# A change to a kernel

A Trainium2 kernel in raw Bass. Each change is traced through the code before it is run; then its result is given, and at the end why.

## The inputs

From the reference program:

~~~python
kernel_name = 'mk_adj_preln_d4_adj_r2_0abb9e'
~~~

The reference program's inputs, by name, type and shape:

~~~text
x: float32 [2048, 128]
adj: float32 [2048, 2048]
L0_gnn_W: float32 [128, 128]
L0_gnn_b: float32 [128]
L1_gnn_W1: float32 [64, 128]
L1_gnn_W2: float32 [64, 64]
L1_gnn_W3: float32 [64, 128]
L1_gnn_U1: float32 [2, 128, 128]
L1_gnn_U2: float32 [2, 128, 128]
L1_gnn_ln_g: float32 [128]
L1_gnn_ln_b: float32 [128]
L2_gnn_W: float32 [128, 128]
L3_gnn_weight: float32 [128, 128]
L3_gnn_bias: float32 [128]
~~~

## The kernel

This version passes the check below. Parts that the changes do not touch are left out, as marked.

~~~python
from contextlib import ExitStack, contextmanager
import numpy as np
import concourse.bass as bass
from concourse import mybir
ALU = mybir.AluOpType
ACT = mybir.ActivationFunctionType
AX = mybir.AxisListType
F32 = mybir.dt.float32
I32 = mybir.dt.int32
U8 = mybir.dt.uint8
P = 128
N = 2048
NT = N // P
DA = 64
BK = 512
G = BK // P
NB = NT // G
# ... lines 18 to 30 left out
UNIT = 2 * P
UNITS = N // UNIT
# ... lines 33 to 40 left out
MAXNORM = float(np.float32(1.0 - 1e-5))
CLIP = float(np.float32(1.0 - 1e-7))
ATANH_MAXNORM = 0.5 * float(np.log((1.0 + MAXNORM) / (1.0 - MAXNORM)))
TINY = 1e-15
W1T, W3T, W2T, U1T, U2T, L2WT, L3WT = 0, 1, 2, 3, 5, 7, 8
B0, LNG, LNB, B3 = 0, 1, 2, 3
class Steps:
    def __init__(self, eng, sem):
        self.eng, self.sem, self.base, self.n = eng, sem, 0, 0
    def put(self, ins):
        ins.then_inc(self.sem, 1)
        self.n += 1
    def wait(self, back=0):
        self.eng.wait_ge(self.sem, self.base + self.n - back)
# ... lines 55 to 61 left out
    def loop(self, i, trips, each):
        at = self.base + self.n
        self.base, self.n = at + i * each, 0
        yield
        assert self.n == each, (self.n, each)
        self.base, self.n = at + trips * each, 0
def over(ap, shape):
    return ap.unsqueeze(2).to_broadcast(shape)
def gnn_kernel(nc, x, adj, W0, b0, W1, W2, W3, U1, U2, ln_g, ln_b, L2W, L3W, b3, out):
    x_rows = x.rearrange("(t p) c -> p t c", p=P)
    out_rows = out.rearrange("(t p) c -> p t c", p=P)
# ... lines 73 to 80 left out
    with ExitStack() as ctx:
        def sb(name, shape, dt=F32):
            return ctx.enter_context(nc.sbuf_tensor(name, shape, dt))
        def sem(name):
            return ctx.enter_context(nc.semaphore(name))
        AT = sb("AT", [P, UNITS, NT, UNIT])
        row = AT[:, :, :, :].rearrange("p u j c -> p (u j c)").rearrange("p (r n) -> p r n", n=N)
        EA = sb("EA", [P, G, N])
        EB = row[:, 0:G, :]
        K = sb("K", [P, NT, P])
        hr = sb("hr", [P, NT, P])
        R = sb("R", [P, NT, P])
        XT = sb("XT", [P, N])
        XR = XT[:, :].rearrange("p (t c) -> p t c", c=P)
        keys = K[0:DA, :, :].rearrange("p t c -> p (t c)")
        ST = [sb(f"ST{i}", [P, BK]) for i in range(2)]
        T = sb("T", [P, G, P])
        WT = sb("WT", [P, 9, P])
        BC = sb("BC", [P, 4, P])
# ... lines 100 to 103 left out
        act_junk = [row[:, 8, 3 * BK:4 * BK].bitcast(U8), BC[:, :, :].rearrange("p m c -> p (m c)").bitcast(U8)]
        slab = AT[:, 2, :, :]
# ... lines 106 to 120 left out
        M = EA[:, 2, :].rearrange("p (t c) -> p t c", c=P)
# ... lines 122 to 124 left out
        U = EA[:, 0, :].rearrange("p (t c) -> p t c", c=P)
# ... lines 126 to 133 left out
        ex = sb("ex", [P, 2, 3 * NT])
        sm = sb("sm", [P, 6, G])
        negmax = sb("negmax", [P, 2, G])
        mxv = sb("mxv", [P, 2])
        Z = sb("Z", [P, 2, G])
# ... lines 139 to 143 left out
        soft, num, den, pa, pb, ahead, seen8, after, f_old = [se[:, m, :] for m in range(9)]
# ... lines 145 to 157 left out
        ne = sb("ne", [P, G])
        bi = sb("bi", [P, 1], I32)
        s4 = sb("s4", [P, 6, G])
        clip = sb("clip", [P, 3])
        fl = sb("fl", [P, 32], I32)
        ft = sb("ft", [P, 32], I32)
# ... lines 164 to 169 stand in the diff
        PS = ctx.enter_context(nc.psum_tensor("PS", [P, 8, BK], F32))
        def bank(b):
            return PS[:, b, :]
        def halves(b):
            return PS[:, b, :].rearrange("p (a c) -> p a c", c=UNIT)
        def rows(b):
            return PS[:, b, :].rearrange("p (k c) -> p k c", c=P)
        names = """in_x in_small ident_ok expo_ok wt_t wt_ok nat_sum at_t at_out pw_in pw_out h_ready h_t h_st
            s_mm s_out nd_ok deg_t deg_s deg_d1 deg_d2 y_ok ps_mm ps_st ps_t ps_u ps_row ps_z z_dma
            sums x1_dma late_in dve_steps act_steps pool_steps k_mm k_out t1_mm t1_out q_mm q_out
            logits_ok negmax_ok exp_ok round_steps kept_ok e_turned e_copied ex_mm ex_ok
# ... lines 181 to 187 stand in the diff
         k_mm, k_out, t1_mm, t1_out, q_mm, q_out, logits_ok, negmax_ok, exp_ok, round_steps,
         kept_ok, e_turned, e_copied, ex_mm, ex_ok, ex_turned, exT_ok, z_mm, z_ok,
# ... lines 190 to 196 stand in the diff
                    "act": (h_st, s_out, ps_st, mx_sb), "dve": (ps_row,)}
        def start_at_one(eng, name):
            for s in one_from[name]:
# ... lines 200 to 205 stand in the diff
            return 2 * ((2 * G - 1) * (gi - gi // NB - 1) + G * m)
        block = ctx.enter_context(nc.Block())
        raw = hr
        small = [(W0s, W0), (BC[:, B0, :], b0.unsqueeze(0).to_broadcast([P, P])), (raw[0:DA, 0, :], W1),
                 (raw[0:DA, 1, :], W3), (raw[0:DA, 2, 0:DA], W2), (raw[:, 3, :], U1[0]), (raw[:, 4, :], U1[1]),
                 (raw[:, 5, :], U2[0]), (raw[:, 6, :], U2[1]), (raw[:, 7, :], L2W), (raw[:, 8, :], L3W)]
        def blk_tiles(i):
            return bass.ds(i * G, G)
        @block.sync
        def _(sp):
            start_at_one(sp, "sync")
            for s in range(G):
                sp.dma_start(EA[:, s, :], adj_tiles[:, s, :]).then_inc(nat_in[s], 16)
                if s == 0:
                    sp.dma_start(K[:, :, :], x_rows).then_inc(in_x, 16)
            with sp.Fori(1, NB) as i:
                for s in range(G):
                    sp.wait_ge(at_t, (i * G + s - G + 1) * 4)
                    sp.wait_ge(nat_sum, i * G + s - G + 1)
                    sp.dma_start(EA[:, s, :], adj_tiles[:, bass.ds(i * G + s, 1), :]).then_inc(nat_in[s], 16)
            sp.wait_ge(deg_s, 1)
            sp.dma_start(deg_dram, ST[1][0:NT, 0:P]).then_inc(deg_d1, 16)
            sp.wait_ge(deg_d1, 16)
            sp.wait_ge(at_t, 4 * NT)
            sp.dma_start(EA[:, 3, :], deg_dram.rearrange("t p -> (t p)").unsqueeze(0).to_broadcast([P, N]))\
              .then_inc(deg_d2, 16)
            sp.wait_ge(at_out, 4 * NT + 4)
            with sp.Fori(0, UNITS) as u:
                sp.dma_start(keep_at[:, bass.ds(u, 1), :, :], AT[:, bass.ds(u, 1), :, :]).then_inc(at_saved, 16)
            with sp.Fori(0, NB) as i:
                sp.wait_ge(h_ready, NB + i + 1)
                sp.dma_start(keep_x1[:, blk_tiles(i), :], K[:, blk_tiles(i), :]).then_inc(x1_dma, 16)
            sp.wait_ge(at_saved, 16 * UNITS)
            sp.wait_ge(cs_ok, 1)
            sp.wait_ge(ps_mm, NB)
            for u in range(2 * UNITS + 1):
                if u < 2 * UNITS:
                    c = u % UNITS
                    for h in range(2):
                        if u > 0:
                            sp.wait_ge(un_half, 2 * u + h - 1)
                        sp.dma_start(slab[:, h * HALF:(h + 1) * HALF, :], keep_at[:, c, h * HALF:(h + 1) * HALF, :])\
                          .then_inc(slab_in[h], 16)
                if u > 0:
                    p, c = divmod(u - 1, UNITS)
                    q = (u - 1) % 2
                    sp.wait_ge(un_z, u)
                    sp.dma_start(keep_z[p][:, 2 * c:2 * c + 2, :], T[:, 2 * q:2 * q + 2, :]).then_inc(z_dma, 16)
            sp.wait_ge(z_dma, 2 * UNITS * 16)
            def back(u):
                sp.dma_start(AT[:, u, :, :], keep_at[:, u, :, :]).then_inc(at_back, 16)
            back(2)
            sp.wait_ge(logits_ok, NT)
            sp.dma_start(XR, keep_z[0]).then_inc(late_in, 16)
            sp.wait_ge(exp_ok, 2 * NT)
            sp.wait_ge(x1_dma, 16 * NB)
            sp.dma_start(K[:, :, :], keep_x1).then_inc(late_in, 16)
            sp.wait_ge(kept_ok, 2 * NB - 1)
            sp.dma_start(z2r, keep_z[1]).then_inc(late_in, 16)
            for s in range(G):
                if s == G - 1:
                    sp.wait_ge(z_summed, 1)
                sp.dma_start(EA[:, s, :], adj_tiles[:, s, :]).then_inc(nat_in[s], 16)
            sp.wait_ge(kept_ok, 2 * NB)
            for n, src in ((1, ln_g), (2, ln_b), (3, b3)):
                sp.dma_start(BC[:, n, :], src.unsqueeze(0).to_broadcast([P, P])).then_inc(bc_dma, 16)
            for u in (0, 1, 5):
                back(u)
            sp.wait_ge(z_ok, 2 * NT)
            for u in (3, 4, 6, 7):
                back(u)
            with sp.Fori(1, NB) as i:
# ... lines 278 to 286 stand in the diff
            pool.memset(ident[:, :], 0.0).then_inc(pool_steps, 1)
            pool.wait_ge(pool_steps, 1)
            pool.affine_select(out=ident[:, :], in_=ident[:, :], compare_op=ALU.not_equal, fill=1.0, base=0,
                               pattern=[[-1, P]], channel_multiplier=1).then_inc(ident_ok, 1)
            pool.memset(ex[:, 0, :], -0.5).then_inc(expo_ok, 1)
            pool.memset(ex[:, 1, :], 0.5).then_inc(expo_ok, 1)
            pool.wait_ge(ident_ok, 1)
            pool.wait_ge(expo_ok, 2)
            def power(dst, src, e, n, count):
                pool.wait_ge(pw_in, count)
                pool.tensor_tensor(dst, src, ex[:, e, 0:n], ALU.pow).then_inc(pw_out, 1)
            with pool.Fori(0, NB) as i:
                power(sm[:, 3, :], sm[:, 2, :], 0, G, i + 1)
            n = NB
            power(Dn[:, :], rs[:, :], 0, NT, n + 1)
            power(ndr[:, :], nd[:, :], 0, NT, n + 2)
            n += 2
            with pool.Fori(0, NB) as i:
                power(sm[:, 3, :], sm[:, 2, :], 0, G, n + 1 + i)
            n += NB
            power(esc[:, :], cs[:, :], 1, NT, n + 1)
            n += 1
            for gi in range(STEPS * NB):
# ... lines 310 to 312 left out
                pool.tensor_tensor(sZ[:, gi % 2, :], Z[:, gi % 2, :], ex[:, 1, 0:G], ALU.pow).then_inc(root_ok, 1)
                if gi == 2 * NB - 1:
                    pool.wait_ge(late_in, 3 * 16)
                    pool.tensor_tensor(XR, XR, z2r, ALU.add).then_inc(z_summed, 1)
                    pool.wait_ge(z_summed, 1)
                    pool.tensor_tensor(XR, XR, hr[:, :, :], ALU.add).then_inc(z_summed, 1)
            with pool.Fori(0, NB) as i:
                for q in range(2):
                    power(sm[:, 3 + 2 * q, :], sm[:, 2 + 2 * q, :], 0, G, n + 1 + q + 2 * i)
            n += 2 * NB
# ... lines 323 to 334 stand in the diff
                p = src.shape[0]
                return pe.transpose(dst, src, ident[0:p, 0:p])
            start_at_one(pe, "pe")
            pe.wait_ge(ident_ok, 1)
            with pe.Fori(0, NB) as i:
                for s in range(G):
                    t = i * G + s
                    pe.wait_ge(nat_in[s], 16 * (i + 1))
                    for b in range(4):
                        pe.wait_ge(at_out, 4 * t + b + 1)
                        for k in range(4):
                            j = 4 * b + k
                            tr = turn(bank(4 + b)[:, k * P:(k + 1) * P], EA[:, s, j * P:(j + 1) * P])
                        tr.then_inc(at_t, 1)
                    if s == 2:
                        pe.wait_ge(h_ready, i + 1)
                        pe.wait_ge(h_st, 1 + i)
                        for k in range(4):
                            tr = turn(bank(0)[:, k * P:(k + 1) * P], T[:, k, :])
                        tr.then_inc(h_t, 1)
                    if s == 3:
# ... lines 356 to 358 left out
                        for k in range(4):
                            mm = pe.matmul(bank(1)[:, k * P:(k + 1) * P], ST[0][:, k * P:(k + 1) * P], W0s,
                                           start=True, stop=True)
                        mm.then_inc(s_mm, 1)
            pe.wait_ge(at_out, 4 * NT + 4)
            turn(bank(4)[:, 0:DA], raw[0:DA, 0, :])
            turn(bank(4)[:, P:P + DA], raw[0:DA, 1, :])
            turn(bank(4)[0:DA, 2 * P:2 * P + DA], raw[0:DA, 2, 0:DA])
            turn(bank(4)[:, 3 * P:4 * P], raw[:, 3, :])
            for k in range(4):
                turn(bank(5)[:, k * P:(k + 1) * P], raw[:, 4 + k, :])
            turn(bank(6)[:, 0:P], raw[:, 8, :]).then_inc(wt_t, 1)
            pe.wait_ge(nd_ok, 1)
            turn(bank(2)[0:NT, 0:P], nd[:, :]).then_inc(deg_t, 1)
            def passes(p, left, unit_diagonal):
                def rows_out(b, q):
                    pe.wait_ge(ps_st, 1 + NB * p + b + 1)
                    pe.wait_ge(ps_row, 1 + NB * p + b)
                    for k in range(4):
                        tr = turn(bank(6)[:, k * P:(k + 1) * P], ST[q][:, k * P:(k + 1) * P])
                    tr.then_inc(ps_t, 1)
                for i in range(NB // 2):
                    for q in range(2):
                        b = 2 * i + q
                        pe.wait_ge(ps_st, 1 + NB * p + 2 * i)
                        for j in range(NT):
                            mm = pe.matmul(halves(4 + q), left[:, j, :], AT[:, 2 * b:2 * b + 2, j, :],
                                           start=(j == 0), stop=(j == NT - 1))
                            if unit_diagonal and j == 0:
                                for k in range(4):
                                    pe.matmul(bank(4 + q)[:, k * P:(k + 1) * P],
                                              left[:, 4 * b + k, :],
                                              ident[:, :], start=False, stop=False)
                            if q == 1 and j == 3:
                                rows_out(2 * i, 0)
                        mm.then_inc(ps_mm, 1)
                    rows_out(2 * i + 1, 1)
            def unit_sums(u):
# ... lines 397 to 403 left out
                for j in range(NT):
                    if j % HALF == 0:
                        pe.wait_ge(slab_in[j // HALF], 16 * (u + 1))
                    mm = pe.matmul(bank(6)[:, 2 * P:4 * P], left[:, j, :], slab[:, j, :],
# ... lines 408 to 415 left out
            def unit_rows(u):
# ... lines 417 to 419 left out
                if p == 0:
                    for k in range(2):
                        tr = turn(bank(6)[:, (2 + k) * P:(3 + k) * P], st[:, k * P:(k + 1) * P])
# ... lines 423 to 425 left out
                for k in range(2):
                    mm = pe.matmul(bank(7)[:, (2 + k) * P:(3 + k) * P], st[:, k * P:(k + 1) * P], WT[:, U1T + p, :],
# ... lines 428 to 432 left out
            for b in range(NB):
# ... lines 434 to 438 left out
                for k in range(4):
                    tr = turn(bank(b)[:, k * P:(k + 1) * P], hr[:, 4 * b + k, :])
# ... lines 441 to 459 left out
            def means(step, g):
# ... lines 461 to 465 left out
                for k in range(G):
                    mm = pe.matmul(bank(6)[:, MEANS + G * (gi % 2) + k:MEANS + G * (gi % 2) + k + 1],
                                   ST[1][0:DA, k * P:(k + 1) * P], ksum[0:DA, :], start=True, stop=True)
                mm.then_inc(mean_mm, 1)
            def logits(step, g, k):
# ... lines 471 to 480 left out
                for n in range(4):
                    mm = pe.matmul(bank(half(gi, k) + n), ST[1][0:DA, k * P:(k + 1) * P],
# ... lines 483 to 500 left out
            def projected(step, g, k):
                pe.wait_ge(exT_ok, G * (NB * step + g) + k + 1)
                aT = xaT[:, (G * g + k) * P:(G * g + k + 1) * P] if step == 0 else xa2T[:, k * P:(k + 1) * P]
                mm = pe.matmul(bank(7)[:, P:2 * P], aT, WT[:, U2T + step, :], start=True, stop=(step == 0))
                if step == 1:
                    mm = pe.matmul(bank(7)[:, P:2 * P], ident[:, :], R[:, G * g + k, :], start=False, stop=True)
                mm.then_inc(z_mm, 1)
            def attend(step, g, k, between=None):
# ... lines 509 to 517 left out
                def turns(b):
# ... lines 519 to 523 left out
                    for n in range(4):
                        j = 4 * b + n
                        tr = turn(bank(4 + b % 2)[:, n * P:(n + 1) * P], cands[k][:, j * P:(j + 1) * P])
                    tr.then_inc(e_turned, 1)
                def mults(b):
# ... lines 529 to 532 left out
                    for n in range(4):
                        j = 4 * b + n
                        mm = pe.matmul(bank(6)[:, 0:P], stg[b % 2][:, n * P:(n + 1) * P], left[:, j, :],
# ... lines 536 to 594 left out
            def multiplied(t):
                pe.wait_ge(nat_in[t % G], 16 * (NB + t // G + 1))
                pe.wait_ge(h2_ok, t // G + 1)
                for n in range(4):
                    mm = pe.matmul(bank(n), hr[:, t, :], EA[:, t % G, n * BK:(n + 1) * BK],
                                   start=(t == 0), stop=(t == NT - 1))
                mm.then_inc(m_mm, 1)
            for t in range(NT):
                multiplied(t)
            for n in range(NB):
                pe.wait_ge(m_st, n + 1)
                for k in range(4):
                    tr = turn(bank(4 + n)[:, k * P:(k + 1) * P], ST[n % 2][:, k * P:(k + 1) * P])
                tr.then_inc(m_t, 1)
            pe.wait_ge(y_ok, 2)
            pe.wait_ge(at_back, 16 * UNITS)
            def combined(b, part):
                q = b % 2
                if part == 0:
                    pe.wait_ge(ps_st, 1 + NB + b + 1)
                    pe.wait_ge(ps_row, 1 + NB + b)
                    for k in range(4):
                        tr = turn(bank(6)[:, k * P:(k + 1) * P], ST[q][:, k * P:(k + 1) * P])
                    tr.then_inc(ps_t, 1)
                elif part == 1:
                    pe.wait_ge(xc_ok, b + 1)
                    for k in range(4):
                        tr = turn(bank(7)[:, k * P:(k + 1) * P], T[:, k, :])
                    tr.then_inc(xc_t, 1)
                    pe.wait_ge(xc_st, b + 1)
                    for k in range(4):
                        mm = pe.matmul(bank(0)[:, k * P:(k + 1) * P], xs[:, k * P:(k + 1) * P], WT[:, L2WT, :],
                                       start=True, stop=True)
                    mm.then_inc(xc_mm, 1)
                else:
                    pe.wait_ge(h3_ok, b + 1)
                    for k in range(4):
                        tr = turn(bank(1)[:, k * P:(k + 1) * P], T[:, k, :])
                    tr.then_inc(h3_t, 1)
                    pe.wait_ge(h3_st, b + 1)
                    pe.wait_ge(mx_sb, 1 + b)
                    for k in range(4):
                        mm = pe.matmul(bank(2)[:, k * P:(k + 1) * P], hs[:, k * P:(k + 1) * P], WT[:, L3WT, :],
                                       start=True, stop=True)
                    mm.then_inc(mx_mm, 1)
            for b in range(NB):
                pe.wait_ge(ps_st, 1 + NB + b - 1)
                for j in range(NT):
                    mm = pe.matmul(halves(4 + b % 2), R[:, j, :], AT[:, 2 * b:2 * b + 2, j, :],
                                   start=(j == 0), stop=(j == NT - 1))
                    if b > 0 and j in (1, 5):
                        combined(b - 1, j // 4)
                mm.then_inc(ps_mm, 1)
                if b > 0:
# ... lines 649 to 656 stand in the diff
                act.sem_inc(act_steps, 1)
            def copy(dst, src):
                return act.activation(dst, src, ACT.Copy)
            start_at_one(act, "act")
            act.preload_act_table_set("natural_log_exp_and_others")
            for dst, src in small:
                act.dma_start(dst, src).then_inc(in_small, 16)
            act.sem_inc(at_out, 4)
            with act.Fori(0, NB) as i:
                for s in range(G):
                    t = i * G + s
                    for b in range(4):
                        act.wait_ge(at_t, 4 * t + b + 1)
                        settle()
                        copy(AT[:, bass.ds(2 * i + s // 2, 1), 4 * b:4 * b + 4, s % 2 * P:s % 2 * P + P]
                             .rearrange("p u j c -> p (u j) c"), rows(4 + b)).then_inc(at_out, 1)
                    if s == 2:
                        act.wait_ge(h_t, 1 + i + 1)
                        act.wait_ge(s_mm, 1 + i)
                        copy(ST[0][:, :], bank(0)).then_inc(h_st, 1)
                    if s == 3:
                        act.wait_ge(s_mm, 1 + i + 1)
                        settle()
                        copy(R[:, blk_tiles(i), :], rows(1)).then_inc(s_out, 1)
            act.wait_ge(wt_t, 1)
            copy(WT[:, 0, 0:DA], bank(4)[:, 0:DA]).then_inc(wt_ok, 1)
            copy(WT[:, 1, 0:DA], bank(4)[:, P:P + DA]).then_inc(wt_ok, 1)
            copy(WT[0:DA, 2, 0:DA], bank(4)[0:DA, 2 * P:2 * P + DA]).then_inc(wt_ok, 1)
            copy(WT[:, 3, :], bank(4)[:, 3 * P:4 * P]).then_inc(wt_ok, 1)
            copy(WT[:, 4:8, :], rows(5)).then_inc(wt_ok, 1)
            copy(WT[:, 8, :], bank(6)[:, 0:P]).then_inc(wt_ok, 1)
            act.wait_ge(deg_t, 1)
            copy(ST[1][0:NT, 0:P], bank(2)[0:NT, 0:P]).then_inc(deg_s, 1)
            def block_out(p, i, q, waits):
                b = 2 * i + q
                act.wait_ge(ps_mm, NB * p + b + 1)
                for s, v in waits:
                    act.wait_ge(s, 1 + v + 2 * i)
                copy(ST[q][:, :], bank(4 + q)).then_inc(ps_st, 1)
            act.wait_ge(deg_d1, 16)
            with act.Fori(0, NB // 2) as i:
                for n in range(8):
                    j = 8 * i + n
                    col = AT[:, :, bass.ds(j, 1), :].rearrange("p u j c -> p u (j c)")
                    act.activation(EA[:, n % 2, :].rearrange("p (u c) -> p u c", c=UNIT), col, ACT.Copy, accum_out=cs[:, bass.ds(j, 1)])\
# ... lines 702 to 705 left out
                for q in range(2):
                    block_out(0, i, q, [(ps_t, 0)])
            for b in range(NB):
                act.wait_ge(h_t, 1 + NB + b + 1)
                copy(XT[:, b * BK:(b + 1) * BK], bank(b)).then_inc(h_st, 1)
            def queries(step, g):
                gi = NB * step + g
                act.wait_ge(t1_mm, gi + 1)
                copy(ST[0][0:DA, :], bank(7)[0:DA, :]).then_inc(t1_out, 1)
# ... lines 715 to 741 left out
            def exponential(step, g, k):
# ... lines 743 to 751 left out
                act.activation(E[:, k, :], PS[:, b:b + 4, :].rearrange("p a b -> p (a b)"), ACT.Exp,
                               bias=negmax[:, g % 2, k:k + 1],
                               accum_out=Z[:, g % 2, k:k + 1]).then_inc(exp_ok, 1)
# ... lines 755 to 766 left out
            def sums_below(step, g, m, tiles):
# ... lines 768 to 773 left out
                for k in tiles:
                    for f, func in enumerate((ACT.Relu, ACT.Sign)):
                        if n > 1:
                            act.wait_ge(sum_ok, n - 1)
                        act.activation(act_junk[f], E[:, k, :], func, scale=-1.0, bias=th[:, k:k + 1],
                                       accum_out=below[:, f, k:k + 1]).then_inc(sum_ok, 1)
# ... lines 780 to 807 left out
            for step in range(STEPS):
                if step == 0:
                    act.wait_ge(x1_dma, 16 * NB)
                for n in range(4):
                    act.wait_ge(k_mm, 4 * step + n + 1)
                    act.activation(keys[:, n * BK:(n + 1) * BK], bank(n)[0:DA, :], ACT.Copy,
                                   accum_out=ksum4[0:DA, n:n + 1]).then_inc(k_out, 1)
# ... lines 815 to 853 left out
            for n in range(NB):
# ... lines 855 to 857 left out
                copy(ST[n % 2][:, :], bank(n)).then_inc(m_st, 1)
            act.wait_ge(m_t, NB)
            for b in range(NB + 1):
                if b > 0:
                    c = b - 1
                    act.wait_ge(xc_t, c + 1)
                    act.wait_ge(xc_mm, 1 + c)
                    copy(xs, bank(7)).then_inc(xc_st, 1)
                    act.wait_ge(h3_ok, c + 1)
                    for k in range(G):
                        act.activation(sqj[:, k, :], T[:, k, :], ACT.Square,
                                       accum_out=hy[:, 0, c * G + k:c * G + k + 1])\
                           .then_inc(h3_sq, 1)
                    act.wait_ge(h3_t, 1 + c + 1)
                    act.wait_ge(mx_mm, 1 + c)
                    copy(hs, bank(1)).then_inc(h3_st, 1)
                if b < NB:
                    act.wait_ge(ps_mm, NB + b + 1)
                    act.wait_ge(ps_t, 1 + NB + b - 1)
                    copy(ST[b % 2][:, :], bank(4 + b % 2)).then_inc(ps_st, 1)
                if b > 0:
                    act.wait_ge(mx_mm, 1 + c + 1)
                    act.wait_ge(h3_sq, (c + 1) * G)
                    for k in range(G):
                        act.activation(sqj[:, k, :], rows(2)[:, k, :], ACT.Square,
                                       accum_out=hy[:, 1, c * G + k:c * G + k + 1]).then_inc(mx_sq, 1)
                    copy(M[:, c * G:(c + 1) * G, :], rows(2)).then_inc(mx_sb, 1)
                    act.wait_ge(mx_sq, (c + 1) * G)
            def function(dst, src, f, n, **k):
                act.wait_ge(af_in, n)
                act.activation(dst, src, f, **k).then_inc(af_out, 1)
            def logs(n):
                function(hy[:, 8, :], hy[:, 7, :], ACT.Ln, n, bias=1.0)
                function(hy[:, 9, :], hy[:, 7, :], ACT.Ln, n, scale=-1.0, bias=1.0)
# ... lines 892 to 903 stand in the diff
            GP = [P, G, P]
            def tt(o, x0, x1, op):
                return dve.tensor_tensor(o, x0, x1, op)
            def ts(o, x0, s1, op1, s2=None, op2=None):
                return dve.tensor_scalar(o, x0, s1, s2, op1, op2) if op2 is not None else \
                    dve.tensor_scalar(o, x0, s1, None, op1)
            def stt(o, x0, s, op0, x1, op1, **k):
                return dve.scalar_tensor_tensor(out=o, in0=x0, scalar=s, in1=x1, op0=op0, op1=op1, **k)
            def total(o, x0, op=ALU.add):
                return dve.tensor_reduce(o, x0, AX.X, op)
            def centred(dst, src):
                v.settle()
                v(total(sm[:, 0, :], src))
                v(ts(sm[:, 1, :], sm[:, 0, :], 1.0 / P, ALU.mult))
                v(tt(dst, src, over(sm[:, 1, :], GP), ALU.subtract))
            def variance(c, sq, q=0):
                v(tt(sq, c, c, ALU.mult))
                v(total(sm[:, 0, :], sq))
                ts(sm[:, 2 + 2 * q, :], sm[:, 0, :], 1.0 / P, ALU.mult, LN_EPS, ALU.add).then_inc(pw_in, 1)
            def scaled(c, count, q=0):
                dve.wait_ge(pw_out, count)
                v(tt(c, c, over(sm[:, 3 + 2 * q, :], GP), ALU.mult))
            def normed(src, sq, count):
                centred(T[:, :, :], src)
                variance(T[:, :, :], sq)
                scaled(T[:, :, :], count)
# ... lines 930 to 935 left out
            with dve.Fori(0, NB) as i, v.loop(i, NB, 12):
                for s in range(G):
# ... lines 938 to 940 left out
                    total(nd[:, bass.ds(t, 1)], EA[:, s, :]).then_inc(nat_sum, 1)
                    if s == 0:
                        dve.wait_ge(h_t, 1 + i)
                        centred(T[:, :, :], K[:, blk_tiles(i), :])
                    if s == 1:
                        variance(T[:, :, :], sq_early)
                    if s == 2:
                        scaled(T[:, :, :], i + 1)
                        v(ts(T[:, :, :], T[:, :, :], 0.0, ALU.max))
                        dve.sem_inc(h_ready, 1)
            dve.wait_ge(nat_sum, NT)
            dve.sem_inc(nd_ok, 1)
            v(ts(rs[:, :], nd[:, :], 1.0, ALU.add))
            dve.sem_inc(pw_in, 2)
            v(dve.reciprocal(ri[:, :], rs[:, :]))
            n = NB + 2
            dve.wait_ge(pw_out, n - 1)
            dve.wait_ge(s_out, 1 + NB)
            tt(R[:, :, :], R[:, :, :], over(Dn[:, :], [P, NT, P]), ALU.mult).then_inc(y_ok, 1)
            dve.wait_ge(deg_d2, 16)
            dve.wait_ge(at_out, 4 * NT + 4)
            dve.wait_ge(s_mm, 1 + NB)
# ... lines 963 to 1063 left out
            class Dyn:
# ... lines 1065 to 1067 left out
                def put(self, ins):
                    ins.then_inc(self.sem, 1)
                    self.n += 1
                def wait(self, back=0):
                    dve.wait_ge(self.sem, self.at + (self.n - back))
# ... lines 1073 to 1251 left out
            def masked(w, E):
                for k in range(G):
                    w.put(stt(cands[k], E[:, k, :], s4[:, 0, k:k + 1], ALU.is_ge, E[:, k, :], ALU.mult,
                              accum_out=Sk[:, k:k + 1]))
            def ties(w):
                for k in range(G):
                    w(stt(tied, cands[k], s4[:, 0, k:k + 1], ALU.is_equal, cands[k], ALU.mult,
                          accum_out=Fv[:, k:k + 1]))
                w(ts(s_(3), s_(0), 1.5, ALU.mult))
                w(tt(fl[:, TIE:TIE + G], Fv[:, :], s_(3), ALU.is_gt))
            def cut(E, Tt):
                for k in range(G):
                    load_more(TIE + k)
                    with dve.If(dve.snap(more[0])):
                        c = Dyn(sure_steps, sures, 8)
                        c(stt(tied, cands[k], s4[:, 0, k:k + 1], ALU.is_equal, cands[k], ALU.mult,
                              accum_out=Fv[:, k:k + 1]))
# ... lines 1269 to 1304 left out
            def group(E, gi, left):
# ... lines 1306 to 1367 left out
                v.wait()
                v(ts(Sk[:, :], Sk[:, :], 1e-12, ALU.max))
                dve.reciprocal(rS[:, gi % 2, :], Sk[:, :]).then_inc(kept_ok, 1)
                if left > 0:
# ... lines 1372 to 1374 left out
                    v.wait()
# ... lines 1376 to 1378 left out
            for step in range(STEPS):
                dve.wait_ge(k_out, 4 * (step + 1))
                total(ksum[0:DA, :], ksum4[0:DA, :]).then_inc(ksum_ok, 1)
# ... lines 1382 to 1385 left out
                if step == 0:
                    dve.wait_ge(at_saved, 16 * UNITS)
                    dve.wait_ge(ps_mm, NB)
# ... lines 1389 to 1391 left out
            dve.wait_ge(z_summed, 2)
            dve.wait_ge(bc_dma, 3 * 16)
            dve.wait_ge(z_ok, 2 * NT)
            g_all, b_all = [BC[:, m, :].unsqueeze(1).to_broadcast(GP) for m in (LNG, LNB)]
            sq = [ST[q][:, :].rearrange("p (k c) -> p k c", c=P) for q in range(2)]
            with dve.Fori(0, NB // 2) as i, v.loop(i, NB // 2, 38):
                bt = [blk_tiles(2 * i + q) for q in range(2)]
                for q in range(2):
                    Rb = R[:, bt[q], :]
                    v(tt(Rb, Rb, XR[:, bt[q], :], ALU.add))
                    centred(Rb, Rb)
                    variance(Rb, sq[q], q)
                for q in range(2):
                    Rb, Kb, hb_ = R[:, bt[q], :], K[:, bt[q], :], hr[:, bt[q], :]
# ... lines 1406 to 1411 left out
                for q in range(2):
                    hb_ = hr[:, bt[q], :]
                    scaled(hb_, n + 3 + q + 4 * i, q)
                    v(ts(hb_, hb_, 0.0, ALU.max))
                    dve.sem_inc(h2_ok, 1)
            n += 2 * NB
            for b in range(NB):
                dve.wait_ge(m_t, b + 1)
                v(tt(R[:, b * G:(b + 1) * G, :], rows(4 + b), over(esc[:, b * G:(b + 1) * G], GP), ALU.mult))
            dve.sem_inc(y_ok, 1)
            Ub = U[:, 0:G, :]
# ... lines 1423 to 1428 stand in the diff
                v.settle()
                v(total(mb[:, bt], Ub))
            def combine(i, first):
                bt = blk_tiles(i)
                dve.wait_ge(ps_t, 1 + NB + i + 1)
                if not first:
                    dve.wait_ge(h3_t, 1 + i)
                    dve.wait_ge(h3_sq, G * i)
                v(tt(T[:, :, :], rows(6), over(ndr[:, bt], GP), ALU.mult))
                dve.sem_inc(ps_row, 1)
                v(ts(T[:, :, :], T[:, :, :], 0.9, ALU.mult))
                v(stt(T[:, :, :], hr[:, bt, :], 0.1, ALU.mult, T[:, :, :], ALU.add))
                dve.sem_inc(xc_ok, 1)
                v(stt(K[:, bt, :], T[:, :, :], 0.5, ALU.mult, K[:, bt, :], ALU.add))
                if not first:
                    dve.wait_ge(mx_sb, 1 + i)
                    with_bias(blk_tiles(i - 1))
                dve.wait_ge(xc_mm, 1 + i + 1)
                v(stt(K[:, bt, :], rows(0), 0.5, ALU.mult, K[:, bt, :], ALU.add))
                normed(K[:, bt, :], Ub, n + 1 + i)
                v(ts(T[:, :, :], T[:, :, :], 0.0, ALU.max))
                dve.sem_inc(h3_ok, 1)
            combine(0, True)
            with dve.Fori(1, NB) as i, v.loop(i - 1, NB - 1, 16):
                combine(i, False)
            n += NB
# ... lines 1455 to 1553 stand in the diff
def kernel(**inputs):
    import numpy as _np
    import concourse.bacc as _bacc
    from concourse import mybir as _mybir
    from concourse.bass_utils import run_bass_kernel_spmd as _run
    nc = _bacc.Bacc("TRN2", target_bir_lowering=False, num_devices=1)
# ... lines 1560 to 1568 left out
~~~

## The check

Each version is built for the chip and then run in the instruction-level simulator with its race detector on. The run must end, and the outputs must be finite and agree with the reference within bounds. A version can fail by a data race, a semaphore race, a deadlock, NaN or inf, wrong values, a read of memory that it has not written, or a refusal by the build. The simulator fills memory that was never written with NaN and refuses most reads of bytes that still belong to an earlier tile.

## Change 1, to the kernel above

~~~diff
--- before.py
+++ after.py
@@ -164,6 +164,7 @@
         ones = sb("ones", [P, WINDOW])
         Sk = sb("Sk", [P, G])
         rS = sb("rS", [P, 2, G])
+        kept_pos = [U[:, G * (q + 1):G * (q + 2), :] for q in range(2)]
         hy = EA[:, 1, 2 * BK:2 * BK + 12 * NT].rearrange("p (m t) -> p m t", t=NT)
         sqj = EA[:, 3, 0:BK].rearrange("p (k c) -> p k c", c=P)
         hm = EA[:, 1, 2 * BK + 12 * NT:2 * BK + 13 * NT].bitcast(I32)
@@ -181,7 +182,7 @@
             ex_turned exT_ok z_mm z_ok m_mm h2_ok m_st m_t xc_ok xc_t xc_st xc_mm h3_ok h3_t h3_st
             mx_mm mx_sb af_in af_out out_ok out_dma bc_dma root_ok z_summed h3_sq mx_sq
             sure_steps ksum_ok mean_mm mean_ok lnz_ok gap_ok guess_steps guess_ok
-            cs_ok at_back at_saved un_half un_st un_t un_row un_pr un_z th_ok sum_ok"""
+            cs_ok at_back at_saved un_half un_st un_t un_row un_pr un_z th_ok sum_ok roots_ok fin_sq bias_ok"""
         (in_x, in_small, ident_ok, expo_ok, wt_t, wt_ok, nat_sum, at_t, at_out, pw_in, pw_out,
          h_ready, h_t, h_st, s_mm, s_out, nd_ok, deg_t, deg_s, deg_d1, deg_d2, y_ok, ps_mm, ps_st,
          ps_t, ps_u, ps_row, ps_z, z_dma, sums, x1_dma, late_in, dve_steps, act_steps, pool_steps,
@@ -190,7 +191,7 @@
          m_mm, h2_ok, m_st, m_t, xc_ok, xc_t, xc_st, xc_mm, h3_ok, h3_t, h3_st, mx_mm, mx_sb, af_in,
          af_out, out_ok, out_dma, bc_dma, root_ok, z_summed, h3_sq, mx_sq, sure_steps,
          ksum_ok, mean_mm, mean_ok, lnz_ok, gap_ok, guess_steps, guess_ok,
-         cs_ok, at_back, at_saved, un_half, un_st, un_t, un_row, un_pr, un_z, th_ok, sum_ok) = [sem(n) for n in names.split()]
+         cs_ok, at_back, at_saved, un_half, un_st, un_t, un_row, un_pr, un_z, th_ok, sum_ok, roots_ok, fin_sq, bias_ok) = [sem(n) for n in names.split()]
         slab_in = [sem(f"slab_in{i}") for i in range(2)]
         nat_in = [sem(f"nat_in{i}") for i in range(G)]
         one_from = {"sync": (out_dma,), "pe": (s_mm, h_t, ps_t, xc_mm, mx_mm, h3_t),
@@ -200,6 +201,7 @@
                 eng.sem_inc(s, 1)
         BOTH = (0, NB)
         MEANS = P
+        LN_ROOTS = 5 * NB + 3
         def half(gi, k):
             return 4 * (k % 2) if gi in BOTH else 0
         def sums_by(gi, m=0):
@@ -278,9 +280,9 @@
                 for s in range(G):
                     sp.wait_ge(m_mm, i * G + s - G + 1)
                     sp.dma_start(EA[:, s, :], adj_tiles[:, bass.ds(i * G + s, 1), :]).then_inc(nat_in[s], 16)
-            with sp.Fori(0, NB) as i:
-                sp.wait_ge(out_ok, i + 1)
-                sp.dma_start(out_rows[:, blk_tiles(i), :], T[:, :, :]).then_inc(out_dma, 16)
+            for b in range(NB):
+                sp.wait_ge(out_ok, b + 1)
+                sp.dma_start(out_rows[:, b * G:(b + 1) * G, :], kept_pos[b % 2]).then_inc(out_dma, 16)
             sp.wait_ge(out_dma, 1 + 16 * NB)
         @block.gpsimd
         def _(pool):
@@ -323,12 +325,21 @@
             with pool.Fori(0, NB) as i:
                 power(sm[:, 3, :], sm[:, 2, :], 0, G, n + 1 + i)
             n += NB
-            power(hy[:, 3:6, :].rearrange("p a b -> p (a b)"), hy[:, 0:3, :].rearrange("p a b -> p (a b)"),
-                  1, 3 * NT, n + 1)
-            power(hy[:, 3, :], hy[:, 0, :], 1, NT, n + 2)
-            n += 2
-            with pool.Fori(0, 2 * NB) as i:
-                power(sm[:, 3, :], sm[:, 2, :], 1, G, n + 1 + i)
+            LAST = NT - G
+            pool.wait_ge(bias_ok, 1)
+            pool.tensor_tensor(hy[:, 5, :], hy[:, 2, :], ex[:, 1, 0:NT], ALU.pow).then_inc(roots_ok, 1)
+            for c0, c1 in ((0, LAST), (LAST, NT)):
+                pool.wait_ge(h3_sq, c1)
+                pool.wait_ge(mx_sq, c1)
+                pool.tensor_tensor(hy[:, 3:5, c0:c1], hy[:, 0:2, c0:c1],
+                                   ex[:, 1, 0:2 * (c1 - c0)].rearrange("p (a b) -> p a b", a=2), ALU.pow)\
+                    .then_inc(roots_ok, 1)
+            power(hy[:, 3, :], hy[:, 0, :], 1, NT, n + 1)
+            n += 1
+            for b in range(NB):
+                pool.wait_ge(fin_sq, G * (b + 1))
+                power(sm[:, 2:4, :].rearrange("p a b -> p (a b)"), sm[:, 0:2, :].rearrange("p a b -> p (a b)"),
+                      1, 2 * G, n + 1 + b)
         @block.tensor
         def _(pe):
             def turn(dst, src):
@@ -649,8 +660,26 @@
                     combined(b - 1, 2)
             for part in range(3):
                 combined(NB - 1, part)
-            pe.wait_ge(y_ok, 3)
-            passes(2, XR, False)
+            def last_rows(b):
+                q = b % 2
+                pe.wait_ge(ps_st, 1 + 2 * NB + b + 1)
+                if b > 1:
+                    pe.wait_ge(ps_row, 1 + 2 * NB + b - 1)
+                    pe.wait_ge(fin_sq, G * (b - 1))
+                for k in range(4):
+                    tr = turn(bank(6 + q)[:, k * P:(k + 1) * P], ST[q][:, k * P:(k + 1) * P])
+                tr.then_inc(ps_t, 1)
+            for b in range(NB):
+                pe.wait_ge(ps_st, 1 + 2 * NB + b - 1)
+                for j in range(NT):
+                    if j % G == 0:
+                        pe.wait_ge(y_ok, 3 + j // G)
+                    mm = pe.matmul(halves(4 + b % 2), XR[:, j, :], AT[:, 2 * b:2 * b + 2, j, :],
+                                   start=(j == 0), stop=(j == NT - 1))
+                    if b > 0 and j == 3:
+                        last_rows(b - 1)
+                mm.then_inc(ps_mm, 1)
+            last_rows(NB - 1)
         @block.scalar
         def _(act):
             def settle():
@@ -892,12 +921,19 @@
             logs(1)
             function(hy[:, 9:11, :], hy[:, 7:9, :], ACT.Tanh, 2)
             logs(3)
-            with act.Fori(0, NB // 2) as i:
-                for q in range(2):
-                    block_out(2, i, q, [(ps_t, 2 * NB)])
-                for q in range(2):
-                    act.wait_ge(af_in, 3 + 2 * i + q + 1)
-                    act.activation(sm[:, 5, :], sm[:, 4, :], ACT.Tanh).then_inc(af_out, 1)
+            for b in range(NB):
+                q = b % 2
+                act.wait_ge(ps_mm, 2 * NB + b + 1)
+                act.wait_ge(ps_t, 1 + 2 * NB + b - 1)
+                copy(ST[q][:, :], bank(4 + q)).then_inc(ps_st, 1)
+                act.wait_ge(ps_t, 1 + 2 * NB + b + 1)
+                if b > 0:
+                    act.wait_ge(pw_out, LN_ROOTS + 1 + b)
+                for k in range(G):
+                    act.activation(sqj[:, k, :], rows(6 + q)[:, k, :], ACT.Square,
+                                   accum_out=sm[:, 0, k:k + 1]).then_inc(fin_sq, 1)
+                function(sm[:, 5, :], sm[:, 4, :], ACT.Tanh, 4 + b)
+                act.wait_ge(fin_sq, G * (b + 1))
         @block.vector
         def _(dve):
             v = Steps(dve, dve_steps)
@@ -1423,6 +1459,7 @@
             v(tt(Ub[:, 0, :], BC[:, B3, :], BC[:, B3, :], ALU.mult))
             v(total(mxv[:, 0:1], Ub[:, 0, :]))
             v(dve.tensor_copy(hy[:, 2, :], mxv[:, 0:1].to_broadcast([P, NT])))
+            dve.sem_inc(bias_ok, 1)
             mb = es
             def with_bias(bt):
                 v(tt(Ub, M[:, bt, :], BC[:, B3, :].unsqueeze(1).to_broadcast(GP), ALU.mult))
@@ -1455,99 +1492,107 @@
             ALL = [P, NT, P]
             def h_(m, k=None):
                 return hy[:, m, :] if k is None else hy[:, m:k, :]
-            def artanh(outs):
+            def artanh(outs, between):
                 dve.sem_inc(af_in, 1)
                 v(tt(h_(10), h_(7), h_(7), ALU.mult))
                 v(ts(h_(11), h_(10), 1.0 / 11, ALU.mult))
                 for c in (9, 7, 5, 3):
                     v(stt(h_(11), h_(11), 1.0 / c, ALU.add, h_(10), ALU.mult))
+                v.put(ts(hm[:, :], h_(7), 0.25, ALU.is_ge))
                 v(stt(h_(11), h_(11), 1.0, ALU.add, h_(7), ALU.mult))
-                v(ts(hm[:, :], h_(7), 0.25, ALU.is_ge))
+                between()
                 dve.wait_ge(af_out, outs)
                 v(tt(h_(8), h_(8), h_(9), ALU.subtract))
                 v(ts(h_(8), h_(8), 0.5, ALU.mult))
                 v(dve.copy_predicated(h_(11), hm[:, :], h_(8)))
-            dve.wait_ge(mx_sb, 1 + NB)
-            dve.wait_ge(mx_sq, NT)
-            dve.sem_inc(pw_in, 1)
-            n += 1
-            with_bias(slice(NT - G, NT))
-            dve.wait_ge(pw_out, n)
+            def inverses():
+                for m in range(3):
+                    v.put(dve.reciprocal(h_(m), h_(3 + m)))
+                dve.wait_ge(mx_sb, 1 + NB)
+                with_bias(slice(NT - G, NT))
+            dve.wait_ge(roots_ok, 3)
             v(ts(h_(3, 6), h_(3, 6), TINY, ALU.max))
             v(ts(h_(7), h_(3), CLIP, ALU.min))
-            artanh(2)
-            v(dve.reciprocal(h_(8), h_(3)))
+            artanh(2, inverses)
+            v.put(dve.tensor_copy(h_(8), h_(5)))
             v(tt(h_(7), h_(11), h_(4), ALU.mult))
-            v(tt(h_(7), h_(7), h_(8), ALU.mult))
-            v(dve.tensor_copy(h_(8), h_(5)))
+            v(tt(h_(7), h_(7), h_(0), ALU.mult))
             dve.sem_inc(af_in, 1)
             dve.wait_ge(af_out, 3)
             v(ts(h_(9, 11), h_(9, 11), MAXNORM, ALU.min))
-            v(dve.reciprocal(h_(7), h_(4)))
-            v(dve.reciprocal(h_(8), h_(5)))
-            v(tt(h_(7), h_(7), h_(9), ALU.mult))
-            v(tt(h_(8), h_(8), h_(10), ALU.mult))
-            v(dve.tensor_copy(mxv[:, 0:1], hy[:, 8, 0:1]))
-            hb_scale = mxv[:, 0:1]
-            v(ts(BC[:, 3, :], BC[:, 3, :], hb_scale, ALU.mult))
-            hb = BC[:, 3, :].unsqueeze(1).to_broadcast(ALL)
-            v(tt(h_(0), h_(9), h_(9), ALU.mult))
-            v(tt(h_(1), h_(10), h_(10), ALU.mult))
-            v(ts(h_(2), mb[:, :], hb_scale, ALU.mult))
-            v(tt(h_(2), h_(2), h_(7), ALU.mult))
+            v.put(tt(h_(7), h_(1), h_(9), ALU.mult))
+            v.put(tt(h_(8), h_(2), h_(10), ALU.mult))
+            v.wait()
+            v.put(tt(h_(0, 2), h_(9, 11), h_(9, 11), ALU.mult))
+            v(tt(h_(2), mb[:, :], h_(7), ALU.mult))
+            v(tt(h_(2), h_(2), h_(8), ALU.mult))
+            v.put(tt(h_(5), h_(0), h_(1), ALU.mult))
             v(ts(h_(3), h_(2), 2.0, ALU.mult, 1.0, ALU.add))
-            v(tt(h_(4), h_(3), h_(1), ALU.add))
-            v(tt(h_(5), h_(0), h_(1), ALU.mult))
+            v.put(ts(h_(6), h_(0), -1.0, ALU.mult, 1.0, ALU.add))
+            v.put(tt(h_(4), h_(3), h_(1), ALU.add))
             v(tt(h_(5), h_(5), h_(3), ALU.add))
             v(ts(h_(5), h_(5), TINY, ALU.max))
-            v(dve.reciprocal(h_(6), h_(5)))
-            v(ts(h_(9), h_(0), -1.0, ALU.mult, 1.0, ALU.add))
-            v(tt(h_(4), h_(4), h_(7), ALU.mult))
-            v(tt(h_(4), h_(4), h_(6), ALU.mult))
-            v(tt(h_(9), h_(9), h_(6), ALU.mult))
-            v(tt(M, M, over(h_(4), ALL), ALU.mult))
-            v(tt(U, hb, over(h_(9), ALL), ALU.mult))
-            v(tt(M, M, U, ALU.add))
-            v(tt(U, M, M, ALU.mult))
-            v(total(h_(0), U))
+            v(dve.reciprocal(h_(5), h_(5)))
+            v.put(tt(h_(4), h_(4), h_(5), ALU.mult))
+            v(tt(h_(6), h_(6), h_(5), ALU.mult))
+            v.put(tt(h_(9), h_(4), h_(0), ALU.mult))
+            v.put(tt(h_(10), h_(6), h_(2), ALU.mult))
+            v.put(tt(h_(11), h_(6), h_(1), ALU.mult))
+            v.wait()
+            v.put(stt(h_(9), h_(10), 2.0, ALU.mult, h_(9), ALU.add))
+            v(tt(h_(11), h_(11), h_(6), ALU.mult))
+            v(tt(h_(9), h_(9), h_(4), ALU.mult))
+            v(tt(h_(9), h_(9), h_(11), ALU.add))
+            v(ts(h_(0), h_(9), 0.0, ALU.max))
             dve.sem_inc(pw_in, 1)
             n += 1
+            v.put(tt(h_(4), h_(4), h_(7), ALU.mult))
+            v(tt(h_(6), h_(6), h_(8), ALU.mult))
             dve.wait_ge(pw_out, n)
             v(ts(h_(3), h_(3), TINY, ALU.max))
             v(ts(h_(7), h_(3), MAXNORM, ALU.min))
-            artanh(5)
-            v(dve.reciprocal(h_(8), h_(3)))
-            v(tt(h_(11), h_(11), h_(8), ALU.mult))
-            tt(XR, M, over(h_(11), ALL), ALU.mult).then_inc(y_ok, 1)
-            with dve.Fori(0, NB) as i, v.loop(i, NB, 17):
-                bt = blk_tiles(i)
-                dve.wait_ge(ps_t, 1 + 2 * NB + i + 1)
-                dve.wait_ge(out_dma, 1 + 16 * i)
-                dve.wait_ge(h3_t, 1 + NB)
-                v(dve.tensor_copy(T[:, :, :], rows(6)))
+            artanh(5, lambda: v(dve.reciprocal(h_(0), h_(3))))
+            v(tt(h_(11), h_(11), h_(0), ALU.mult))
+            v.put(tt(h_(4), h_(4), h_(11), ALU.mult))
+            v(tt(h_(6), h_(6), h_(11), ALU.mult))
+            b3_all = BC[:, B3, :].unsqueeze(1).to_broadcast(GP)
+            for b in range(NB):
+                bt = slice(b * G, (b + 1) * G)
+                v(tt(U[:, bt, :], b3_all, over(hy[:, 6, bt], GP), ALU.mult))
+                for t in range(b * G, (b + 1) * G):
+                    v.put(stt(XR[:, t, :], M[:, t, :], hy[:, 4, t:t + 1], ALU.mult, U[:, t, :], ALU.add))
+                v.wait()
+                dve.sem_inc(y_ok, 1)
+            v.wait()
+            for b in range(NB):
+                q = b % 2
+                r = kept_pos[q]
+                dve.wait_ge(ps_t, 1 + 2 * NB + b + 1)
+                if b > 1:
+                    dve.wait_ge(out_dma, 1 + 16 * (b - 1))
+                v(ts(r, rows(6 + q), 0.0, ALU.max))
                 dve.sem_inc(ps_row, 1)
-                v(tt(Ub, T[:, :, :], T[:, :, :], ALU.mult))
-                v(total(sm[:, 2, :], Ub))
+                for k in range(G):
+                    v.put(stt(Ub[:, k, :], r[:, k, :], 1.0, ALU.mult, r[:, k, :], ALU.mult,
+                              accum_out=sm[:, 1, k:k + 1]))
+                v.wait()
                 dve.sem_inc(pw_in, 1)
-                dve.wait_ge(pw_out, n + 1 + 2 * i)
-                v(ts(sm[:, 4, :], sm[:, 3, :], TINY, ALU.max))
-                v(dve.reciprocal(sm[:, 0, :], sm[:, 4, :]))
-                v(ts(sm[:, 4, :], sm[:, 4, :], ATANH_MAXNORM, ALU.min))
-                v(tt(sm[:, 0, :], sm[:, 0, :], sm[:, 4, :], ALU.mult))
-                v(tt(T[:, :, :], T[:, :, :], over(sm[:, 0, :], GP), ALU.mult))
-                v(ts(T[:, :, :], T[:, :, :], 0.0, ALU.max))
-                v(tt(Ub, T[:, :, :], T[:, :, :], ALU.mult))
-                v(total(sm[:, 2, :], Ub))
-                dve.sem_inc(pw_in, 1)
-                dve.wait_ge(pw_out, n + 2 + 2 * i)
-                v(ts(sm[:, 4, :], sm[:, 3, :], TINY, ALU.max))
+                dve.wait_ge(pw_out, n + 1 + b)
+                v(ts(sm[:, 2:4, :], sm[:, 2:4, :], TINY, ALU.max))
+                v.put(ts(sm[:, 4, :], sm[:, 2, :], ATANH_MAXNORM, ALU.min))
+                v(dve.reciprocal(sm[:, 2, :], sm[:, 2, :]))
+                v(tt(sm[:, 2, :], sm[:, 2, :], sm[:, 4, :], ALU.mult))
+                v(tt(sm[:, 4, :], sm[:, 2, :], sm[:, 3, :], ALU.mult))
+                v(ts(sm[:, 4, :], sm[:, 4, :], TINY, ALU.max))
                 dve.sem_inc(af_in, 1)
-                v(dve.reciprocal(sm[:, 0, :], sm[:, 4, :]))
-                dve.wait_ge(af_out, 6 + i)
+                v(dve.reciprocal(sm[:, 3, :], sm[:, 4, :]))
+                v(tt(sm[:, 2, :], sm[:, 2, :], sm[:, 3, :], ALU.mult))
+                dve.wait_ge(af_out, 6 + b)
                 v(ts(sm[:, 5, :], sm[:, 5, :], MAXNORM, ALU.min))
-                v(tt(sm[:, 0, :], sm[:, 0, :], sm[:, 5, :], ALU.mult))
-                v(tt(T[:, :, :], T[:, :, :], over(sm[:, 0, :], GP), ALU.mult))
-                v(tt(T[:, :, :], T[:, :, :], K[:, bt, :], ALU.add))
+                v(tt(sm[:, 2, :], sm[:, 2, :], sm[:, 5, :], ALU.mult))
+                for k in range(G):
+                    v.put(stt(r[:, k, :], r[:, k, :], sm[:, 2, k:k + 1], ALU.mult, K[:, b * G + k, :], ALU.add))
+                v.wait()
                 dve.sem_inc(out_ok, 1)
 _INS = ['x', 'adj', 'L0_gnn_W', 'L0_gnn_b', 'L1_gnn_W1', 'L1_gnn_W2', 'L1_gnn_W3', 'L1_gnn_U1', 'L1_gnn_U2',
         'L1_gnn_ln_g', 'L1_gnn_ln_b', 'L2_gnn_W', 'L3_gnn_weight', 'L3_gnn_bias']
~~~

### Trace

1. Hunks in order. Constants: NT=16, G=4, NB=4.
- H1: `kept_pos[q]` = U tiles 4..7 (q=0) and 8..11 (q=1), inside EA[:,0,:].
- H2, H3: new semaphores roots_ok, fin_sq, bias_ok.
- H4: `LN_ROOTS` = 5·4+3 = 23.
- H5 (sync): the output DMA is unrolled and reads `kept_pos[b % 2]` instead of T.
- H6 (pool): roots into hy[5] and hy[3:5] wait on bias_ok, h3_sq, mx_sq; one power on hy[3]; four powers sm[2:4] from sm[0:2].
- H7 (pe): `passes(2,...)` becomes a loop on banks 4/5, with transposes into bank 6+q; waits on y_ok, ps_st, ps_row, fin_sq.
- H8 (act): ST copies, Square of `rows(6 + q)` into sqj with accum sm[0], Tanh into sm[5].
- H9 (dve): bias_ok increment.
- H10 (dve): rewritten algebra on hy; U and XR built per block; final loop reads `rows(6 + q)` into r.

2. pw counts. Pool's n runs NB=4, +2=6, +NB=10, +1=11, +2·NB=19, +NB=23, equal to LN_ROOTS. One pw_in increment is removed on DVE together with the 3·NT power on Pool. `power(hy[:, 3, :], ..., n + 1)` waits pw_in≥24 and leaves pw_out=24. Final powers wait pw_in≥25+b and leave pw_out=25+b. DVE waits `pw_out, n + 1 + b` = 25+b. Act waits `LN_ROOTS + 1 + b` = 24+b: at b=1 that is 25, the power of block 0, which read sm[0] before Act overwrites it. The counts agree.

3. PE and Act counts. ps_st and ps_t stand at 1+2·NB = 9 before the last pass, ps_mm at 8.
- PE b=0 waits ps_st≥8, b=2 waits ≥10 (bank 4 copied for block 0), b=3 waits ≥11 (bank 5 copied for block 1).
- `last_rows(0)` waits ps_st≥10, writes bank 6, ps_t→10. `last_rows(1)` writes bank 7, ps_t→11.
- `last_rows(2)` waits ps_row≥10 and fin_sq≥4, so both readers of bank 6 for block 0 are done; `last_rows(3)` waits ps_row≥11 and fin_sq≥8 for bank 7.
- Act's copy into ST[0] at b=2 waits ps_t≥10, the transpose that read ST[0] for block 0.
- y_ok is 2 before H10 and reaches 3..6, matching `3 + j // G`.
- Earlier readers of banks 6 and 7 (`tt(T, rows(6), ...)`, `copy(xs, bank(7))`) precede y_ok≥3 and ps_st≥11 respectively; `copy(xs, ...)` is waited for by PE through xc_st.
No cycle appears: block 0 needs only y_ok, then ps_mm=9, ps_st=10, ps_t=10, fin_sq=4, pw_in=25, af_in=4.

4. Who reads bank 6+q after `tr.then_inc(ps_t, 1)`? Two engines wait on the same value:
- Act: `act.wait_ge(ps_t, 1 + 2 * NB + b + 1)`, then four `act.activation(sqj[:, k, :], rows(6 + q)[:, k, :], ACT.Square, ...)`.
- DVE: `dve.wait_ge(ps_t, 1 + 2 * NB + b + 1)`, then `v(ts(r, rows(6 + q), 0.0, ALU.max))`.
At b=0 both values are 10 and the bank is 6, all 128 partitions. Is either ordered after the other? Between its ps_t wait and the squares Act has only the pw_out wait, skipped by `if b > 0` at b=0. For b=1 that wait is pw_out≥25, which follows DVE's pw_in increment of block 0, not DVE's read of bank 7 for block 1. DVE has only the out_dma wait for b>1 before its read, and it never waits on fin_sq; fin_sq is awaited by PE, Pool and Act only. ps_row, raised after DVE's read, is awaited only by PE. The Trainium skill, "PSUM — Partial Sum Buffer", states that any two different engines on one bank and quadrant at once raise a collision, a ScalarE read against a VectorE read included, that the hardware does not arbitrate, and that colliding readers mostly get wrong data. Before the change only DVE read `rows(6)` in this phase. The two reads are now released by one increment and unordered on every block: a PSUM bank conflict, first at b=0 on bank 6.

5. Is anything met earlier, in the Pool roots? hy[2] is written by a `v(...)` call before `sem_inc(bias_ok, 1)`. The `__call__` of Steps is left out; `put` is the form without a wait, and `v.wait()` is explicit after it. The slice (0,12) waits h3_sq≥12 and mx_sq≥12, which cover columns 0..11 of hy[0] and hy[1]; (12,16) waits 16. Act's later accumulations write columns 12..15, disjoint from the first slice. ex width needed is 24 of 48, all SBUF operands. DVE's `dve.wait_ge(roots_ok, 3)` needs all three increments before hy[0..2] are overwritten by `inverses`. This closes.

6. DVE chains with `put`. `v.put(ts(hm...))` and the three reciprocals are each followed by a waited instruction whose count includes them. h_(8) gets `tensor_copy` after `copy_predicated` read it and finished. The three puts on h_(9), h_(10), h_(11) write distinct rows, and `v.wait()` precedes the stt and the tt that read them. `v.put(tt(h_(6)...))` reads: `ts(h_(6), h_(0), ...)` completes before the use at `tt(h_(6), h_(6), h_(5))`. Pool reads h_(0) and writes h_(3) while DVE touches only h_(4), h_(6), h_(7), h_(8). Act's Tanh reads h_(7:9) before af_out=3, which DVE awaits before rewriting them. `with_bias` for tiles 12..15 follows `mx_sb, 1 + NB`, which also covers all of M for the XR build.

7. U and kept_pos. All stt reads of U finish at `v.wait()` before r is written. Ub is tiles 0..3, disjoint from 4..11. At b=2, r = kept_pos[0] waits out_dma≥17; DMA 0 is the only one whose data is required, yet DMA 1 may be in flight on the same semaphore once out_ok=2. The Trainium skill, "DMA: Bandwidth & Descriptors", warns that with two DMAs in flight on one semaphore a count can be filled by the later one. So out_dma≥17 can be met by mixed increments: a second fault, possible at b=2 (and ≥33 at b=3). In the old code each DMA waited for all before it. This comes two blocks after step 4.

8. sm and sqj. sm[0] (Act) and sm[1] (DVE) are ordered to Pool by fin_sq and pw_in. Pool's write of sm[2:4] for b+1 follows pw_in, raised after DVE's `v.wait()` of block b. sm[5] for b+1 follows af_in, after DVE's use. af_in runs 4..7, af_out 6..9. sqj rewrites are separated by `act.wait_ge(fin_sq, G * (b + 1))`.

9. Algebra. |new M|² = a²·h0 + 2ab·h2 + b²·h1 with a=h4, b=h6, as coded: (a·h0 + 2b·h2)·a + b·h1·b. The relu commutes with the positive scale, so the values look equivalent.

10. Weighing. Counts, operands and algebra hold, so build and values are not the issue. The unordered Act and DVE reads of bank 6 at b=0 are certain on every schedule and come first. The shared out_dma count at b=2 is later and would be a semaphore race, reached first only if read-against-read on a bank were not reported. The forecast is a data race by PSUM bank conflict.

Verdict before the run: it fails with a data race (chance of passing: 12 in 100).

### Result

The version failed with a data race.

~~~text
PsumBankConflict: PSUM bank conflict (core 0): Activation READ(PS) and the earlier DVE READ(PS) both use PSUM bank 6, partitions 0-31, and nothing orders them: the earlier instruction is DVE instruction #1856 and engine Activation is only synchronized with DVE instructions through #1855.
Prior Instruction I-11771 : DVE TensorScalarPtr wait:S[ps_t]>=10 out=[dt.float32@EA_set+512:[[8192, 128], [1, 512]]] in=[dt.float32@PS_set+3072:[[4096, 128], [1, 512]], 0] op0=AluOpType.max reverse0=False op1=AluOpType.bypass reverse1=False apply_transpose=False is_tensor_scalar_addr=False is_scalar_tensor_tensor=False is_tensor_tensor_scan=False negate_second_output=False  update:S[dve_steps]++1
Current Instruction I-5059 : ACT Activation wait:S[ps_t]>=10 out=[dt.float32@EA_set+6144:[[8192, 128], [1, 128]], dt.float32@sm_set:[[24, 128], [1, 1]]] in=[dt.float32@PS_set+3072:[[4096, 128], [1, 128]], 0, 1, 0] func=ActivationFunctionType.Square  update:S[fin_sq]++1
~~~

## Trying a fix

Step 4 found it: DVE I-11771, the `max`, and ACT I-5059, the `Square`, both wait only for `ps_t`>=10 and read bank 6; ACT knows DVE only through #1855, not #1856. Step 7's shared `out_dma` count is mended too.

~~~diff
--- before.py
+++ after.py
@@ -283,4 +283,5 @@
             for b in range(NB):
                 sp.wait_ge(out_ok, b + 1)
+                sp.wait_ge(out_dma, 1 + 16 * b)
                 sp.dma_start(out_rows[:, b * G:(b + 1) * G, :], kept_pos[b % 2]).then_inc(out_dma, 16)
             sp.wait_ge(out_dma, 1 + 16 * NB)
@@ -1571,4 +1572,5 @@
                 if b > 1:
                     dve.wait_ge(out_dma, 1 + 16 * (b - 1))
+                dve.wait_ge(fin_sq, G * (b + 1))
                 v(ts(r, rows(6 + q), 0.0, ALU.max))
                 dve.sem_inc(ps_row, 1)
~~~

DVE now reads each bank after all four squares of that block, on both banks. No cycle appears: the squares of block b need only `ps_t` and block b-1's power. Each output DMA starts after the previous one has landed, so 17 and 33 are unmixed counts, and the initial 1 satisfies b=0. The remaining risk is a hidden fault in the rewritten algebra or in left-out lines. Chance of passing: 85 in 100.

The patched version passed the check.

The run confirms the `fin_sq` wait as a cure in the simulator; the patched version was not run on a chip. The `out_dma` wait was not tested alone. It unmixes the counts but gives up two output DMAs in flight, which one semaphore per `kept_pos` slot would keep. In the forecast, "need only `ps_t` and block b-1's power" leaves out Act's queue order: the squares also follow its Tanh of block b-1.

## Why change 1 failed

The rule is from the Trainium skill, "PSUM — Partial Sum Buffer": two engines must not use one bank and quadrant at once, reads against reads included. Before the change only DVE read `rows(6)` in this phase; Act copied banks 4 and 5, so no second reader needed ordering.

The trace in hindsight. Step 4 decided it, with the right pair, bank and count.

The result settles the doubt of step 10: read against read on a bank is reported. Steps 5 and 6 rested on the left-out `__call__` of Steps; the patched version keeps those lines and passed. Step 6 also misquotes a line: `v.put(tt(h_(6)...))` is `v.put(ts(h_(6), h_(0), ...))` in the diff, and its conclusion is unaffected. Step 7's fault was never reported by a run, because the first run stopped at the conflict on bank 6 and the patched version orders the output DMAs.

To carry over. When a change adds a second engine to a PSUM bank, list what each access waits on; two accesses, reads included, by different engines to one bank and quadrant that only the same producer increment releases are unordered and can collide. When DMAs in flight together share a semaphore and only waits on it show which of them have landed, as with a source that becomes double-buffered, check that each slot has its own, or that a DMA which a wait does not count starts only after that wait or after the DMAs it counts have landed.
